# A change to a kernel

A Trainium2 kernel in raw Bass. Each change is traced through the code before it is run; then its result is given, and at the end why.

## The inputs

From the reference program:

~~~python
kernel_name = 'mk_xattn_ffn_d1_seqx_r8_9b7b0c'
~~~

The reference program's inputs, by name, type and shape:

~~~text
x: float32 [64, 64, 128]
ctx_1024: float32 [64, 64, 128]
mask_BxS2_bf1: bool [64, 64]
L0_xattn_Wq: float32 [1024, 128]
L0_xattn_Wk: float32 [1024, 128]
L0_xattn_Wv: float32 [1024, 128]
L0_xattn_Wo: float32 [128, 1024]
L0_xattn_bo: float32 [128]
L0_ffn_gate_w: float32 [16, 128]
L0_ffn_w_gate: float32 [16, 128, 64]
L0_ffn_w_up: float32 [16, 128, 64]
L0_ffn_w_down: float32 [16, 64, 128]
L0_ffn_ws_gate: float32 [128, 64]
L0_ffn_ws_up: float32 [128, 64]
L0_ffn_ws_down: float32 [64, 128]
~~~

## The kernel

This version passes the check below. Parts that the changes do not touch are left out, as marked.

~~~python
from contextlib import ExitStack
import concourse.bass as bass
from concourse import mybir
F32 = mybir.dt.float32
F32R = mybir.dt.float32r
BF16 = mybir.dt.bfloat16
ALU = mybir.AluOpType
ACT = mybir.ActivationFunctionType
AX_X = mybir.AxisListType.X
P = 128
HEADS = 16
HD = 64
SEQ = 64
EXPERTS = 16
# ... lines 15 to 19 left out
def at_least(eng, sem, value):
    if isinstance(value, int) and value <= 0:
        return
    eng.wait_ge(sem, value)
def xattn_moe_kernel(nc, x, ctx_in, mask, Wq, Wk, Wv, Wo, bo, gate_w, w_gate, w_up, w_down,
                     ws_gate, ws_up, ws_down, out):
    batches = x.shape[0]
    PAIRS = batches // 2
    BODIES = PAIRS // 4
    GROUPS = PAIRS // 2
    GT = 2 * P
    BLOCKS = EXPERTS // 2 + 1
    QUADS = PAIRS // 4
    LAG = 3
    QT = 4 * P
    x_tiles = x.rearrange("(t b) s d -> (t b s) d", b=2).rearrange("(t p) d -> p t d", p=P)
    out_tiles = out.rearrange("(t b) s d -> (t b s) d", b=2).rearrange("(t p) d -> p t d", p=P)
    with ExitStack() as stack:
        def sb(name, shape, dt=F32):
            return stack.enter_context(nc.sbuf_tensor(name, shape, dt))
        def sem(name):
            return stack.enter_context(nc.semaphore(name))
        bank = [stack.enter_context(nc.psum_tensor(f"bank{i}", [P, 512], F32)) for i in range(8)]
        rot = bank[0:3]
# ... lines 44 to 49 stand in the diff
        r_lo = sb("r_lo", [P, 2, HEADS, GT], F32R)
        pt_hi = sb("pt_hi", [P, 8, P], F32R)
        pt_lo = sb("pt_lo", [P, 8, P], F32R)
        probs = sb("probs", [P, HEADS, SEQ])
        craw = sb("craw", [P, 2, 4, P])
# ... lines 55 to 61 left out
        m_hi = sb("m_hi", [P, HEADS, P], F32R)
        m_lo = sb("m_lo", [P, HEADS, P], F32R)
        b_hi = sb("b_hi", [P, HEADS, P], F32R)
        b_lo = sb("b_lo", [P, HEADS, P], F32R)
# ... lines 66 to 69 left out
        maskb = sb("maskb", [P, PAIRS, SEQ], BF16)
        tri = sb("tri", [P, SEQ])
        ident = sb("ident", [P, P])
        ident_b = sb("ident_b", [P, P], BF16)
        mask_u8 = sb("mask_u8", [2, PAIRS, SEQ], mask.dtype)
        half_of = sb("half_of", [2, P], BF16)
        bo_col = sb("bo_col", [P, 1])
        gw_row = sb("gw_row", [EXPERTS, P])
        gw_t = sb("gw_t", [P, EXPERTS])
# ... lines 79 to 86 left out
        mean2 = sb("mean2", [P, PAIRS, 1])
        var_eps2 = sb("var_eps2", [P, PAIRS, 1])
        rstd2 = sb("rstd2", [P, PAIRS, 1])
        minus_half = sb("minus_half", [P, 1, 1])
        row_max = sb("row_max", [P, HEADS])
        row_sum = sb("row_sum", [P, HEADS])
        nan_probe = sb("nan_probe", [P, HEADS])
        inv_raw = sb("inv_raw", [P, HEADS])
        inv = sb("inv", [P, HEADS])
        score = sb("score", [P, 4, EXPERTS + 8])
        best = sb("best", [P, 4, 8])
        taken = sb("taken", [P, 4, 8])
        marked = sb("marked", [P, 4, EXPERTS + 8])
        best_sum = sb("best_sum", [P, 4, 1])
        best_inv = sb("best_inv", [P, 4, 1])
        picked = sb("picked", [P, 4, EXPERTS])
# ... lines 103 to 118 stand in the diff
        sg = keys_flat[:, 4096:5632].rearrange("p (n t) -> p n t", n=3)
        hid = keys_flat[:, 5632:8192].rearrange("p (n t) -> p n t", n=5)
        place = lambda n: n % 4 if n < BLOCKS - 1 else 4
        y_t = craw_flat[:, 0:QT]
        out_sb = craw_flat[:, QT:2 * QT].rearrange("p (n d) -> p n d", n=4)
        logit_fix, logit, logit_inv, logit_silu = [
            xn[:].rearrange("p k e -> p (k e)")[:, 64 * k:64 * k + 64].rearrange("p (t e) -> p t e", e=EXPERTS)
            for k in range(4)]
        wd_hi = m_hi[:, 0:BLOCKS, :]
        wd_lo = m_lo[:, 0:BLOCKS, :]
# ... lines 129 to 134 left out
        probs_flat = probs[:].rearrange("p h k -> p (h k)")
        x2_f = probs_flat[:, 0:QT]
        xn2 = probs_flat[:, QT:2 * QT].rearrange("p (n d) -> p n d", n=4)
        flat3 = lambda ap: ap.rearrange("p n d -> p (n d)")
        ffn_parts = [(flat3(wg_hi[:]), flat3(wg_lo[:]), wg_raw), (flat3(wu_hi[:]), flat3(wu_lo[:]), wu_raw),
# ... lines 140 to 145 stand in the diff
        sel_made, mask_neg_made = sem("sel_made"), sem("mask_neg_made")
        m_done, m_hi_made, m_lo_made = sem("m_done"), sem("m_hi_made"), sem("m_lo_made")
        wot_done, wot_copied = sem("wot_done"), sem("wot_copied")
        b_done, b_hi_made, b_lo_made = sem("b_done"), sem("b_hi_made"), sem("b_lo_made")
        mask_spread, mask_made = sem("mask_spread"), sem("mask_made")
        ctx_hi_made, ctx_lo_made = sem("ctx_hi_made"), sem("ctx_lo_made")
        ct_done, ct_hi_made, ct_lo_made = sem("ct_done"), sem("ct_hi_made"), sem("ct_lo_made")
        keys_done, keys_copied = sem("keys_done"), sem("keys_copied")
        ln_step, var_made, rstd_made = sem("ln_step"), sem("var_made"), sem("rstd_made")
        xn_made, xt_done, xt_copied = sem("xn_made"), sem("xt_done"), sem("xt_copied")
        scores_done, max_made, shifted, exp_made = sem("scores_done"), sem("max_made"), sem("shifted"), sem("exp_made")
        sum_made, inv_step, inv_made, probs_made = sem("sum_made"), sem("inv_step"), sem("inv_made"), sem("probs_made")
        pt_done, pt_hi_made, pt_lo_made = sem("pt_done"), sem("pt_hi_made"), sem("pt_lo_made")
        pv_done, r_hi_made, r_lo_made = sem("pv_done"), sem("r_hi_made"), sem("r_lo_made")
        attn_done, attn_copied, attn_turned, x2_made = sem("attn_done"), sem("attn_copied"), sem("attn_turned"), sem("x2_made")
        ffn_hi_made, ffn_lo_made = sem("ffn_hi_made"), sem("ffn_lo_made")
        gwt_done, gwt_copied = sem("gwt_done"), sem("gwt_copied")
        sel_f_made = sem("sel_f_made")
        ln2_step, var2_made, rstd2_made = sem("ln2_step"), sem("var2_made"), sem("rstd2_made")
        xn2_made, x2t_done = sem("xn2_made"), sem("x2t_done")
        x2_hi_made, x2_f_made, x2_lo_made = sem("x2_hi_made"), sem("x2_f_made"), sem("x2_lo_made")
        logit_done, logit_step, logit_made, silu_of_logit = sem("logit_done"), sem("logit_step"), sem("logit_made"), sem("silu_of_logit")
        top_step, route_made, route_turned, route_copied = sem("top_step"), sem("route_made"), sem("route_turned"), sem("route_copied")
        fill_made, route_step = sem("fill_made"), sem("route_step")
        gate_done, up_done, silu_made, hid_made = sem("gate_done"), sem("up_done"), sem("silu_made"), sem("hid_made")
        prod_made, hid_hi_made, hid_lo_made = sem("prod_made"), sem("hid_hi_made"), sem("hid_lo_made")
        y_done, y_copied, y_turned, out_made, out_stored = sem("y_done"), sem("y_copied"), sem("y_turned"), sem("out_made"), sem("out_stored")
        block = stack.enter_context(nc.Block())
        def once(bank_):
            return bank_[:].rearrange("p (b a k) -> p b a k", a=2, k=SEQ)[:, :, 0, :]
        @block.sync
        def _(sp):
            def load_ctx(group, parity):
                for half in range(2):
# ... lines 180 to 196 stand in the diff
                        continue
                    group = 2 * i + parity
                    sp.wait_ge(ctx_lo_made, group + 1)
                    sp.wait_ge(ct_done, group + 1)
                    load_ctx(group + 2, parity)
            with sp.Fori(0, BODIES - 1) as i:
                body(i, False)
            sp.wait_ge(scores_done, 2 * (PAIRS - 2))
            sp.dma_start(wg_raw[:, 0:1024].rearrange("p (e m) -> p e m", m=MID),
                         w_gate.rearrange("e h m -> h e m")).then_inc(ffn_in, 16)
            sp.dma_start(wg_raw[:, 1024:1088], ws_gate).then_inc(ffn_in, 16)
            sp.dma_start(wg_raw[:, 1088:1152], ws_up).then_inc(ffn_in, 16)
            sp.dma_start(wu_raw.rearrange("p (e m) -> p e m", m=MID),
                         w_up.rearrange("e h m -> h e m")).then_inc(ffn_in, 16)
            sp.dma_start(wd_raw[:, 0:1024].rearrange("p (n d) -> p n d", d=P),
                         w_down.rearrange("(n a) m d -> (a m) n d", a=2)).then_inc(ffn_in, 16)
            sp.dma_start(wd_raw[0:MID, 1024:1152], ws_down).then_inc(ffn_in, 16)
            with sp.Fori(0, QUADS) as quad:
                sp.wait_ge(out_made, quad + 1)
                sp.dma_start(out_tiles[:, bass.ds(4 * quad, 4), :], out_sb).then_inc(out_stored, 16)
            sp.wait_ge(out_stored, 16 * QUADS)
        @block.gpsimd
        def _(pool):
# ... lines 220 to 224 left out
            step(nc.gpsimd.memset(ident[:], 0.0))
            step(nc.gpsimd.affine_select(out=ident[:], in_=ident[:], compare_op=ALU.not_equal, fill=1.0,
                                         base=0, pattern=[[-1, P]], channel_multiplier=1))
            nc.gpsimd.tensor_copy(ident_b[:], ident[:]).then_inc(consts_made, 1)
            step(nc.gpsimd.memset(tri[:], 0.0))
            for half in range(2):
                rows = tri[half * SEQ:(half + 1) * SEQ, :]
                nc.gpsimd.affine_select(out=rows, in_=rows, compare_op=ALU.is_ge, fill=MASKED, base=0,
                                        pattern=[[-1, SEQ]], channel_multiplier=1).then_inc(consts_made, 1)
            step(nc.gpsimd.memset(half_of[:], 1.0))
            step(nc.gpsimd.affine_select(out=half_of[:], in_=half_of[:], compare_op=ALU.is_ge, fill=0.0,
                                         base=0, pattern=[[1, P]], channel_multiplier=-SEQ))
            nc.gpsimd.affine_select(out=half_of[:], in_=half_of[:], compare_op=ALU.is_ge, fill=0.0,
                                    base=SEQ - 1, pattern=[[-1, P]], channel_multiplier=SEQ).then_inc(consts_made, 1)
            def split_ctx(group, parity, round_):
                at_least(pool, pv_done, 8 * (group - 1))
# ... lines 241 to 247 left out
            def normalise(pair):
                pool.wait_ge(inv_made, pair + 1)
                for half in range(2):
                    heads = slice(8 * half, 8 * half + 8)
                    nc.gpsimd.tensor_tensor(probs[:, heads, :], probs[:, heads, :],
# ... lines 253 to 287 left out
            def spread_ones():
# ... lines 289 to 291 left out
                for first_row in (0, EXPERTS):
# ... lines 293 to 318 left out
            def quad_body(quad, first, last):
                for n in range(BLOCKS):
# ... lines 321 to 323 left out
                    if n == 4 and first:
# ... lines 325 to 332 left out
                quad_body(quad, False, False)
            quad_body(QUADS - 1, False, True)
        @block.tensor
        def _(pe):
            def three(out_, a_hi, a_lo, b_hi_, b_lo_, start=True, stop=True):
# ... lines 338 to 374 stand in the diff
                    last = nc.tensor.transpose(rot[1][:, b * P:(b + 1) * P], craw[:, parity, b, :], ident[:])
                last.then_inc(ct_done, 1)
            def turn_x(group, into):
                pe.wait_ge(xn_made, group + 1)
                for k in range(2):
                    last = nc.tensor.transpose(into[:, k * P:(k + 1) * P], xn[:, k, :], ident[:])
                last.then_inc(xt_done, 1)
            def project_keys(j, into):
                for a in range(2):
                    h = 2 * j + a
                    last = three(into[:, a * GT:(a + 1) * GT], m_hi[:, h, :], m_lo[:, h, :], ct_hi[:], ct_lo[:])
                last.then_inc(keys_done, 1)
            def scores(pair, s):
                parity, r = s // 2, s % 2
                group = (pair - r) // 2 if isinstance(pair, int) else None
                for half in range(2):
                    at_least(pe, shifted, 2 * (pair - 1) + half + 1)
                    seen = maskb[:, bass.ds(pair, 1), :].to_broadcast([P, 8, SEQ])
                    nc.tensor.matmul(score_bank[half][:], ident_b[:], seen, start=True, stop=False,
                                     skip_group_check=True)
                    for b in range(2):
                        col = r * P + b * SEQ
                        last = nc.tensor.matmul(score_bank[half][b * SEQ:(b + 1) * SEQ, :],
                                                xt[:, parity, col:col + SEQ],
                                                keys[:, parity, 8 * half:8 * half + 8, col:col + SEQ],
                                                start=False, stop=True, skip_group_check=True)
                    last.then_inc(scores_done, 1)
            def turn_probs(pair, v, into):
                pe.wait_ge(probs_made, 2 * pair + v + 1)
                for k in range(4):
                    src = probs[:, 8 * v + 2 * k:8 * v + 2 * k + 2, :].rearrange("p h k -> p (h k)")
                    last = nc.tensor.transpose(into[:, k * P:(k + 1) * P], src, ident[:])
                last.then_inc(pt_done, 1)
            def probs_by_ctx(pair, s, b):
                parity, r = s // 2, s % 2
                for part in range(3):
                    w = c_lo if part == 1 else c_hi
                    m = pt_lo if part == 2 else pt_hi
                    for h2 in range(2):
                        if part == 0:
                            at_least(pe, r_lo_made, 4 * pair + 2 * b + h2 - 1)
                        rows = slice(h2 * SEQ, (h2 + 1) * SEQ)
                        last = nc.tensor.matmul(pv_bank[h2][:], w[rows, parity, 2 * r + b, :],
                                                m[rows, :, b * SEQ:(b + 1) * SEQ],
                                                start=(part == 0), stop=(part == 2))
                        if part == 2:
                            last.then_inc(pv_done, 1)
            def add_heads(group, parity, heads):
                for h in heads:
                    last = three(acc[:, 0:GT], b_hi[:, h, :], b_lo[:, h, :], r_hi[:, parity, h, :],
                                 r_lo[:, parity, h, :], start=(h == 0), stop=(h == HEADS - 1))
                if heads[-1] == HEADS - 1:
                    last.then_inc(attn_done, 1)
            def turn_attn(group, into):
                pe.wait_ge(attn_copied, group + 1)
                for k in range(2):
                    last = nc.tensor.transpose(into[:, k * P:(k + 1) * P], attn_t[:, k * P:(k + 1) * P], ident[:])
                last.then_inc(attn_turned, 1)
            gate_bank, up_bank, spread_bank, misc = bank[0:2], bank[2:4], bank[4:6], bank[6]
            def turn_x2(quad, into):
                pe.wait_ge(xn2_made, quad + 1)
                for k in range(4):
                    last = nc.tensor.transpose(into[:, k * P:(k + 1) * P], xn2[:, k, :], ident[:])
                last.then_inc(x2t_done, 1)
            def logits(quad, into):
                pe.wait_ge(x2_f_made, quad + 1)
                for k in range(4):
                    last = nc.tensor.matmul(into[:, k * EXPERTS:(k + 1) * EXPERTS], x2_f[:, k * P:(k + 1) * P],
                                            gw_t[:], start=True, stop=True)
                last.then_inc(logit_done, 1)
            def turn_route(quad, into):
                pe.wait_ge(route_made, quad + 1)
                at_least(pe, out_made, quad - 1)
                for k in range(4):
# ... lines 449 to 477 stand in the diff
                    group = 2 * i + parity
                    last_group = last and parity == 1
                    if not (last and s == 3):
                        if r == 0:
                            at_least(pe, keys_copied, 8 * group + 8)
                        else:
                            pe.wait_ge(xt_copied, group + 2)
                            pe.wait_ge(keys_copied, 8 * (group + 1) + 8)
                        scores(pair + 1, (s + 1) % 4)
                    at_least(pe, pt_lo_made, 2 * pair)
                    if r == 0:
                        if not last_group:
                            pe.wait_ge(keys_copied, 8 * (group + 1) + 3)
                        turn_probs(pair, 0, rot[0])
                        if not last_group:
                            pe.wait_ge(keys_copied, 8 * (group + 1) + 4)
                        turn_probs(pair, 1, rot[1])
                    else:
                        if not last_group:
                            pe.wait_ge(keys_copied, 8 * (group + 1) + 8)
                        else:
                            at_least(pe, x2_made, group - 2)
# ... lines 500 to 503 left out
                    after_first = not (first and parity == 0)
                    if after_first:
                        if r == 0:
                            pe.wait_ge(r_lo_made, 8 * group)
                            at_least(pe, attn_copied, group - 1)
# ... lines 509 to 512 left out
                        project_keys(5, rot[0])
                    if r == 1 and not last:
                        pe.wait_ge(ct_lo_made, group + 3)
                        project_keys(0, rot[1])
                        pe.wait_ge(pt_lo_made, 2 * pair + 1)
                        project_keys(1, rot[2])
# ... lines 519 to 524 stand in the diff
                    if r == 0 and not last_group:
                        project_keys(6, rot[1])
                        pe.wait_ge(keys_copied, 8 * (group + 1) + 5)
                        project_keys(7, rot[2])
                        pe.wait_ge(keys_copied, 8 * (group + 1) + 6)
                        turn_x(group + 1, rot[0])
                        if not last:
                            pe.wait_ge(keys_copied, 8 * (group + 1) + 7)
                            turn_ctx(group + 2, parity, i + 1)
                    if r == 1 and not last:
                        project_keys(2, rot[0])
                        pe.wait_ge(keys_copied, 8 * (group + 2) + 1)
                        project_keys(3, rot[1])
                    if r == 1 and not first:
                        pe.wait_ge(keys_copied, 8 * (group + 2) + 2) if not last else pe.wait_ge(pt_lo_made, 2 * pair + 1)
                        turn_attn(group - 2, rot[2])
                    if after_first:
                        add_heads(group - 1, 1 - parity, range(8 * r + 4, 8 * r + 8))
# ... lines 543 to 550 stand in the diff
                body(i, False, False)
            body(BODIES - 1, False, True)
            pe.wait_ge(x2_f_made, 1)
            turn_attn(GROUPS - 2, rot[1])
            def rest_of_attention():
                pe.wait_ge(r_lo_made, 4 * PAIRS)
                pe.wait_ge(attn_copied, GROUPS - 1)
                add_heads(GROUPS - 1, 1, range(HEADS))
            def up(quad, n):
# ... lines 560 to 563 left out
                if n < BLOCKS - 1:
                    at_least(pe, prod_made, step_no - 1 if n > 1 else step_no - 2)
                if isinstance(quad, int) and quad == 0 and n == 1:
                    pe.wait_ge(x2_made, GROUPS - 1)
                if n == BLOCKS - 1:
                    at_least(pe, hid_made, 8 * quad + n - 1)
# ... lines 570 to 574 left out
                at_least(pe, hid_made, 8 * quad + n - 1)
                three(up_bank[q][:], wu_hi[:, n, :], wu_lo[:, n, :], hi, lo)
            def spread(quad, n):
                q = n % 2
                if n == 0:
                    pe.wait_ge(route_copied, quad + 1)
                    pe.wait_ge(sel_made, 1)
                    at_least(pe, prod_made, BLOCKS * quad)
                nc.tensor.matmul(spread_bank[q][:], sel[:, n, :], route_t, start=True, stop=True
                                 ).then_inc(up_done, 1)
            def down(quad, n):
                rows = P if n < BLOCKS - 1 else MID
                if n == 0:
                    at_least(pe, y_copied, quad)
# ... lines 589 to 592 left out
                last = three(acc[:], wd_hi[0:rows, n, :], wd_lo[0:rows, n, :], hid_hi[0:rows, place(n)],
# ... lines 594 to 596 left out
            def quad_body(quad, first, last):
                for n in range(BLOCKS):
                    if n == 0:
                        pe.wait_ge(x2_lo_made, quad + 1)
                    if first and n == 1:
# ... lines 602 to 605 left out
                    if first and n == 0:
                        rest_of_attention()
                        up(quad, 1)
                        turn_route(0, score_bank[1])
                    elif n == 0:
                        turn_route(quad, misc)
# ... lines 612 to 615 left out
                    elif not first:
# ... lines 617 to 619 left out
                    if n == 1 and not last:
                        turn_x2(quad + 1, misc)
                    if n == 2 and not last:
                        logits(quad + 1, misc)
                    if n == 5 and not first:
                        turn_y(quad - 1, last)
            def continue_first(quad):
                pe.wait_ge(r_lo_made, 4 * PAIRS)
                turn_x2(quad + 1, misc)
                turn_attn(GROUPS - 1, acc[:, GT:2 * GT])
            def turn_y(quad, last):
# ... lines 631 to 633 left out
                for k in range(4):
                    ins = nc.tensor.transpose(misc[:, k * P:(k + 1) * P], y_t[:, k * P:(k + 1) * P], ident[:])
                ins.then_inc(y_turned, 1)
            pe.wait_ge(ffn_lo_made, 2)
            pe.wait_ge(pt_lo_made, 2 * PAIRS)
# ... lines 639 to 641 left out
            quad_body(QUADS - 1, False, True)
            for n in range(BLOCKS - LAG, BLOCKS):
                down(QUADS - 1, n)
            pe.wait_ge(out_made, QUADS - 1)
            turn_y(QUADS - 1, True)
# ... lines 647 to 662 stand in the diff
            def x_t(group, parity, src):
                act.wait_ge(xt_done, group + 1)
                at_least(act, scores_done, 4 * (group - 1))
                copy(xt[:, parity, :], src[:, 0:GT]).then_inc(xt_copied, 1)
            def keys_out(group, parity, j, src):
                act.wait_ge(keys_done, 8 * group + j + 1)
                if j == 0:
                    at_least(act, scores_done, 4 * (group - 1))
                copy(keys[:, parity, 2 * j:2 * j + 2, :].rearrange("p h t -> p (h t)"), src[:]
                     ).then_inc(keys_copied, 1)
            def exponentials(pair, half):
                act.wait_ge(shifted, 2 * pair + half + 1)
                part = probs[:, 8 * half:8 * half + 8, :]
                nc.scalar.activation(part, part, ACT.Exp, scale=HD ** -0.5).then_inc(exp_made, 1)
            def probs_t_high(pair, v, src):
                act.wait_ge(pt_done, 2 * pair + v + 1)
                if v == 0:
                    at_least(act, pv_done, 4 * pair)
                copy(pt_hi[:, 4 * v:4 * v + 4, :].rearrange("p h q -> p (h q)"), src[:]).then_inc(pt_hi_made, 1)
            def r_high(pair, s, b):
                parity, r = s // 2, s % 2
                for h2 in range(2):
                    act.wait_ge(pv_done, 4 * pair + 2 * b + h2 + 1)
                    col = r * P + b * SEQ
                    dst = r_hi[:, parity, :, col:col + SEQ].rearrange("p (n a) q -> p n a q", a=2)[:, :, h2, :]
                    copy(dst, pv_bank[h2][:].rearrange("p (n q) -> p n q", q=SEQ)).then_inc(r_hi_made, 1)
            def attn_out(group):
                act.wait_ge(attn_done, group + 1)
                at_least(act, attn_turned, group)
                nc.scalar.activation(attn_t[:], acc[:, 0:GT], ACT.Identity, bias=bo_col[:, 0:1]
# ... lines 693 to 709 stand in the diff
                copy(x2_f, src[:]).then_inc(x2_f_made, 1)
            def weight_high(k):
                hi, lo, raw = ffn_parts[k]
                act.wait_ge(ffn_in, 16 * 6)
                copy(hi, raw).then_inc(ffn_hi_made, 1)
            def body(i, first, last):
                for s in range(4):
# ... lines 717 to 719 left out
                    if r == 0 and not (first and parity == 0) and not (first and parity == 1):
# ... lines 721 to 727 left out
                    for j in range(4):
# ... lines 729 to 736 left out
                        if j < 2 and not (last and s == 3):
                            exponentials(pair + 1, j)
# ... lines 739 to 750 left out
            gate_bank, spread_bank = bank[0:2], bank[4:6]
# ... lines 752 to 754 left out
            def route_out(quad, src):
                act.wait_ge(route_turned, quad + 1)
                copy(route_t, src[0:2 * EXPERTS, :]).then_inc(route_copied, 1)
            def silu(quad, n):
# ... lines 759 to 761 left out
                at_least(act, prod_made, step_no - 2)
# ... lines 763 to 765 left out
            def hid_high(quad, n):
# ... lines 767 to 773 left out
                copy(hid_hi[0:rows, place(n)], hid[0:rows, place(n)]).then_inc(hid_hi_made, 1)
            def y_out(quad):
                act.wait_ge(y_done, quad + 1)
                copy(y_t, acc[:]).then_inc(y_copied, 1)
            def quad_body(quad, first, last):
                for n in range(BLOCKS):
                    if n == LAG and not first:
                        y_out(quad - 1)
                    silu(quad, n)
                    if first and n == 0:
                        attn_out(GROUPS - 1)
                        route_out(0, score_bank[1])
                    elif n == 0:
                        route_out(quad, misc)
                    if n == 1 and not last:
                        x2_high(quad + 1, misc)
                    if n > 0:
                        hid_high(quad, n - 1)
                    elif not first:
# ... lines 793 to 795 left out
            act.wait_ge(pv_done, 4 * PAIRS)
            act.wait_ge(sel_f_made, 1)
            copy(sel, sel_f).then_inc(sel_made, 1)
# ... lines 799 to 804 left out
            quad_body(QUADS - 1, False, True)
            hid_high(QUADS - 1, BLOCKS - 1)
            y_out(QUADS - 1)
        @block.vector
        def _(dve):
# ... lines 810 to 816 stand in the diff
                dve.wait_ge(sem_, value)
                nc.vector.memset(wait_cell[:], 0.0)
            def statistics(group):
                for k in range(2):
                    tile = flat(xall[:, bass.ds(2 * group + k, 1), :])
                    last = nc.vector.bn_stats(stats[:, k, :], tile)
                last.then_inc(ln_step, 1)
                wait_before(ln_step, 2 * group + 1)
                for k in range(2):
                    last = nc.vector.bn_aggr(mean_var[:, k, :], stats[:, k, :])
                last.then_inc(ln_step, 1)
                dve.wait_ge(ln_step, 2 * group + 2)
                nc.vector.tensor_scalar(var_eps[:, 0:2, :], mean_var[:, 0:2, 1:2], LN_EPS, None, ALU.add
                                        ).then_inc(var_made, 1)
            def layer_norm(group):
                dve.wait_ge(rstd_made, group + 1)
                at_least(dve, xt_done, group)
                for k in range(2):
                    tile = flat(xall[:, bass.ds(2 * group + k, 1), :])
# ... lines 836 to 857 stand in the diff
                dve.wait_ge(ct_hi_made, group + 1)
                sub(ct_lo[:].rearrange("p (b k) -> p b k", k=SEQ), once(rot[1]),
                    ct_hi[:].rearrange("p (b k) -> p b k", k=SEQ)).then_inc(ct_lo_made, 1)
            def maximum(pair, half):
                dve.wait_ge(scores_done, 2 * pair + half + 1)
                nc.vector.tensor_reduce(row_max[:, 8 * half:8 * half + 8],
                                        score_bank[half][:].rearrange("p (h k) -> p h k", k=SEQ), AX_X, ALU.max
                                        ).then_inc(max_made, 1)
            def shift(pair, half):
                heads = slice(8 * half, 8 * half + 8)
                dve.wait_ge(max_made, 2 * pair + half + 1)
                if half == 0:
                    at_least(dve, pt_done, 2 * pair)
                sub(probs[:, heads, :], score_bank[half][:].rearrange("p (h k) -> p h k", k=SEQ),
                    row_max[:, heads].unsqueeze(2).to_broadcast([P, 8, SEQ])).then_inc(shifted, 1)
            def sums(pair):
                for half in range(2):
                    heads = slice(8 * half, 8 * half + 8)
                    dve.wait_ge(exp_made, 2 * pair + half + 1)
                    nc.vector.tensor_reduce(row_sum[:, heads], probs[:, heads, :], AX_X, ALU.add
# ... lines 878 to 882 left out
                at_least(dve, probs_made, 2 * pair)
                nc.vector.scalar_tensor_tensor(inv[:], nan_probe[:], 0.0, inv_raw[:], ALU.mult, ALU.add
                                               ).then_inc(inv_made, 1)
            def probs_t_low(pair, v, src):
                dve.wait_ge(pt_hi_made, 2 * pair + v + 1)
                part = slice(4 * v, 4 * v + 4)
                sub(flat(pt_lo[:, part, :]), src[:], flat(pt_hi[:, part, :])).then_inc(pt_lo_made, 1)
            def r_low(pair, s, b):
                parity, r = s // 2, s % 2
                col = r * P + b * SEQ
                for h2 in range(2):
                    dve.wait_ge(r_hi_made, 4 * pair + 2 * b + h2 + 1)
                    pick = lambda t: t[:, parity, :, col:col + SEQ].rearrange("p (n a) q -> p n a q", a=2)[:, :, h2, :]
                    sub(pick(r_lo), pv_bank[h2][:].rearrange("p (n q) -> p n q", q=SEQ), pick(r_hi)
                        ).then_inc(r_lo_made, 1)
            def add_attn(group, src):
                dve.wait_ge(attn_turned, group + 1)
                tiles = xall[:, bass.ds(2 * group, 2), :]
                nc.vector.tensor_tensor(tiles, src[:, 0:GT].rearrange("p (t d) -> p t d", d=P), tiles, ALU.add
                                        ).then_inc(x2_made, 1)
            def statistics2(group):
                wait_before(x2_made, group + 1)
                for k in range(2):
                    last = nc.vector.bn_stats(stats2[:, k, :], flat(xall[:, bass.ds(2 * group + k, 1), :]))
# ... lines 907 to 915 left out
            def layer_norm2(quad):
                at_least(dve, x2t_done, quad)
                for k in range(4):
                    last = nc.vector.tensor_scalar(xn2[:, k, :], flat(xall[:, bass.ds(4 * quad + k, 1), :]),
                                                   flat(mean2[:, bass.ds(4 * quad + k, 1), :]),
# ... lines 921 to 927 stand in the diff
            for half in range(2):
# ... lines 929 to 934 stand in the diff
                    pair, parity, r = 4 * i + s, s // 2, s % 2
                    group = 2 * i + parity
                    more = not (last and s == 3)
                    if more:
                        maximum(pair + 1, 0)
# ... lines 940 to 943 left out
                    if last and s == 3:
                        dve.wait_ge(pt_done, 2 * PAIRS)
# ... lines 946 to 954 left out
                    if r == 1 and not first:
                        add_attn(group - 2, rot[2])
                    if r == 1 and not last:
                        layer_norm(group + 2)
                    r_low(pair, s, 1)
                    if r == 0 and not last:
                        statistics(group + 2)
# ... lines 962 to 967 stand in the diff
            up_bank, spread_bank, misc = bank[2:4], bank[4:6], bank[6]
            dve.wait_ge(fill_made, 4)
            def fix_logits(quad, src):
                z = src[:, 0:4 * EXPERTS].rearrange("p (t e) -> p t e", e=EXPERTS)
                dve.wait_ge(logit_done, quad + 1)
                nc.vector.tensor_scalar(logit_fix[:], z, 0.0, 1e-20, ALU.is_equal, ALU.mult).then_inc(logit_step, 1)
                dve.wait_ge(logit_step, 2 * quad + 1)
                at_least(dve, silu_of_logit, quad)
# ... lines 976 to 979 left out
            def pick_experts(quad):
# ... lines 981 to 983 left out
                real = score[:, :, 0:EXPERTS]
# ... lines 985 to 992 left out
            def mark_experts(quad):
                t0 = 8 * quad
                real = score[:, :, 0:EXPERTS]
# ... lines 996 to 1002 left out
                nc.vector.scalar_tensor_tensor(picked[:], marked[:, :, 0:EXPERTS], -3.0, real, ALU.is_lt, ALU.mult
                                               ).then_inc(top_step, 1)
                dve.wait_ge(top_step, t0 + 8)
            def split_route(quad):
                nc.vector.scalar_tensor_tensor(route[:], picked[:], TOP_SCALE,
                                               best_inv[:].to_broadcast([P, 4, EXPERTS]), ALU.mult, ALU.mult
                                               ).then_inc(route_step, 1)
                dve.wait_ge(route_step, 2 * quad + 1)
                at_least(dve, route_turned, quad)
                nc.vector.tensor_copy(route2[:, :, 0:EXPERTS], route[:]).then_inc(route_step, 1)
                dve.wait_ge(route_step, 2 * quad + 2)
                sub(route2[:, :, EXPERTS:2 * EXPERTS], route[:], route2[:, :, 0:EXPERTS]).then_inc(route_made, 1)
            def product(quad, n):
                step_no = BLOCKS * quad + n
                dve.wait_ge(silu_made, step_no + 1)
                at_least(dve, hid_lo_made, step_no - 3)
# ... lines 1019 to 1028 left out
            def add_experts(quad):
                dve.wait_ge(y_turned, quad + 1)
                at_least(dve, out_stored, 16 * quad)
                nc.vector.tensor_tensor(out_sb, misc[:].rearrange("p (t d) -> p t d", d=P),
                                        xall[:, bass.ds(4 * quad, 4), :], ALU.add).then_inc(out_made, 1)
# ... lines 1034 to 1084 left out
~~~

## The check

Each version is built for the chip and then run in the instruction-level simulator with its race detector on. The run must end, and the outputs must be finite and agree with the reference within bounds. A version can fail by a data race, a semaphore race, a deadlock, NaN or inf, wrong values, a read of memory that it has not written, or a refusal by the build. The simulator fills memory that was never written with NaN and refuses most reads of bytes that still belong to an earlier tile. The race detector takes semaphore waits and drains, with what follows from them, as order. Queue order serves between TensorE's matmuls and transposes, except in the row-tile case below; on another engine it does not order a compute instruction's write after an earlier compute instruction's read, whatever the distance. It also counts as data races, when nothing orders them, two engines on one PSUM bank and 32-partition quadrant, reads included; two matmuls from different row tiles of one tiling mode into one bank and quadrant; and two Pool instructions in which different Q7 cores both read or both write the same 16 partitions, the cores being counted from each operand's start partition. A wait on an engine's compute instruction covers its earlier compute instructions. Most reads of SBUF or PSUM bytes last written under another tensor's name are refused, padding included.

## Change 1, to the kernel above

~~~diff
--- before.py
+++ after.py
@@ -44,6 +44,7 @@
         score_bank = bank[3:5]
         pv_bank = bank[5:7]
         acc = bank[7]
+        b_bank = [pv_bank[0], pv_bank[1], acc, pv_bank[0]]
         xall = sb("xall", [P, PAIRS, P])
         keys = sb("keys", [P, 2, HEADS, GT])
         r_hi = sb("r_hi", [P, 2, HEADS, GT], F32R)
@@ -103,16 +104,16 @@
         route = sb("route", [P, 4, EXPERTS])
         route2 = sb("route2", [P, 4, 2 * EXPERTS], F32R)
         keys_flat = keys[:].rearrange("p a h t -> p (a h t)")
-        wq_s = keys_flat[0:HD, 0:2048].rearrange("p (h e) -> p h e", h=HEADS)
-        wk_s = keys_flat[0:HD, 2048:4096].rearrange("p (h e) -> p h e", h=HEADS)
-        wv_s = keys_flat[0:HD, 4096:6144].rearrange("p (h e) -> p h e", h=HEADS)
-        wo_t = keys_flat[0:HD, 6144:8192].rearrange("p (h e) -> p h e", h=HEADS)
-        mask_neg = keys_flat[0:2, 0:1024].bitcast(BF16).rearrange("b (t k) -> b t k", k=SEQ)
+        by_two = lambda ap: ap.rearrange("p (n e) -> p n e", e=P)
+        wq_s, wk_s, wo_s = by_two(keys_flat[:, 0:1024]), by_two(keys_flat[:, 1024:2048]), keys_flat[:, 2048:3072]
+        late_x = xall[:, PAIRS // 2:PAIRS, :].rearrange("p t d -> p (t d)")
+        wv_s, wo_t = by_two(late_x[:, 0:1024]), by_two(late_x[:, 1024:2048])
+        mask_neg = probs[:].rearrange("p h k -> p (h k)")[0:2, :].bitcast(BF16).rearrange("b (t k) -> b t k", k=SEQ)
+        of_head = lambda w, h: w[(h % 2) * HD:(h % 2 + 1) * HD, h // 2, :]
         craw_flat = craw[:].rearrange("p a b e -> p (a b e)")
         sel_f = craw_flat[0:2 * EXPERTS, :].rearrange("p (n r) -> p n r", n=8)
         sel = pt_lo[0:2 * EXPERTS]
         route_t = pt_hi[0:2 * EXPERTS, 0:4, :].rearrange("p n t -> p (n t)")
-        wo_s = probs[:].rearrange("p h k -> p (h k)")
         wg_raw = keys_flat[:, 0:1152]
         wu_raw = keys_flat[:, 1152:2176]
         wd_raw = keys_flat[:, 2176:3328]
@@ -140,6 +141,7 @@
                      (flat3(wd_hi[:, 0:8, :]), flat3(wd_lo[:, 0:8, :]), wd_raw[:, 0:1024]),
                      (wd_hi[0:MID, 8, :], wd_lo[0:MID, 8, :], wd_raw[0:MID, 1024:1152])]
         wk_in, wo_in, x_first_in, x_rest_in = sem("wk_in"), sem("wo_in"), sem("x_first_in"), sem("x_rest_in")
+        x_late_in = sem("x_late_in")
         wv_in, mask_in, small_in, ffn_in = sem("wv_in"), sem("mask_in"), sem("small_in"), sem("ffn_in")
         ctx_landed = [sem("ctx_even_in"), sem("ctx_odd_in")]
         pool_step, consts_made = sem("pool_step"), sem("consts_made")
@@ -180,17 +182,17 @@
                     sp.dma_start(craw[half * SEQ:(half + 1) * SEQ, parity],
                                  ctx_in[bass.ds(4 * group, 4)].rearrange("b k e -> k b e")
                                  ).then_inc(ctx_landed[parity], 16)
-            sp.dma_start(wq_s, Wq.rearrange("(h d) e -> d h e", d=HD)).then_inc(wk_in, 16)
-            sp.dma_start(wk_s, Wk.rearrange("(h d) e -> d h e", d=HD)).then_inc(wk_in, 16)
+            sp.dma_start(wk_s, Wk.rearrange("(n p) e -> p n e", p=P)).then_inc(wk_in, 16)
+            sp.dma_start(wq_s, Wq.rearrange("(n p) e -> p n e", p=P)).then_inc(wk_in, 16)
+            load_ctx(0, 0)
             sp.dma_start(wo_s, Wo).then_inc(wo_in, 16)
-            sp.dma_start(wv_s, Wv.rearrange("(h d) e -> d h e", d=HD)).then_inc(wv_in, 16)
-            load_ctx(0, 0)
-            sp.dma_start(xall[:, 0:4, :], x_tiles[:, 0:4, :]).then_inc(x_first_in, 16)
+            sp.dma_start(wv_s, Wv.rearrange("(n p) e -> p n e", p=P)).then_inc(wv_in, 16)
             load_ctx(1, 1)
-            sp.dma_start(mask_u8[:], mask.rearrange("(t b) k -> b t k", b=2)).then_inc(mask_in, 16)
             sp.dma_start(bo_col[:], bo.rearrange("(d a) -> d a", a=1)).then_inc(small_in, 16)
             sp.dma_start(gw_row[:], gate_w).then_inc(small_in, 16)
-            sp.dma_start(xall[:, 4:PAIRS, :], x_tiles[:, 4:PAIRS, :]).then_inc(x_rest_in, 16)
+            sp.dma_start(xall[:, 4:PAIRS // 2, :], x_tiles[:, 4:PAIRS // 2, :]).then_inc(x_rest_in, 16)
+            sp.wait_ge(b_done, 4)
+            sp.dma_start(xall[:, PAIRS // 2:PAIRS, :], x_tiles[:, PAIRS // 2:PAIRS, :]).then_inc(x_late_in, 16)
             def body(i, last):
                 for parity in range(2):
                     if last:
@@ -338,37 +340,18 @@
                 nc.tensor.matmul(out_, a_hi, b_hi_, start=start, stop=False)
                 nc.tensor.matmul(out_, a_lo, b_hi_, start=False, stop=False)
                 return nc.tensor.matmul(out_, a_hi, b_lo_, start=False, stop=stop)
+            pe.wait_ge(consts_made, 4)
+            pe.wait_ge(mask_neg_made, 1)
+            for c in range(4):
+                nc.tensor.matmul(bank[c][:], half_of[:],
+                                 mask_neg.rearrange("b t k -> b (t k)")[:, 512 * c:512 * c + 512],
+                                 start=True, stop=True).then_inc(mask_spread, 1)
             pe.wait_ge(wk_in, 32)
             for c in range(4):
-                for j in range(4):
-                    h = 4 * c + j
-                    last = nc.tensor.matmul(bank[c][:, j * P:(j + 1) * P], wk_s[:, h, :], wq_s[:, h, :],
-                                            start=True, stop=True)
+                for h in range(4 * c, 4 * c + 4):
+                    last = nc.tensor.matmul(bank[4 + c][:, (h % 4) * P:(h % 4 + 1) * P], of_head(wk_s, h),
+                                            of_head(wq_s, h), start=True, stop=True)
                 last.then_inc(m_done, 1)
-            pe.wait_ge(wo_in, 16)
-            pe.wait_ge(consts_made, 4)
-            for c in range(4):
-                for j in range(4):
-                    h = 4 * c + j
-                    last = nc.tensor.transpose(bank[4 + c][0:HD, j * P:(j + 1) * P],
-                                               wo_s[:, h * HD:(h + 1) * HD], ident[:])
-                last.then_inc(wot_done, 1)
-            pe.wait_ge(wv_in, 16)
-            for c in range(4):
-                pe.wait_ge(m_lo_made, c + 1)
-                pe.wait_ge(wot_copied, c + 1)
-                for j in range(4):
-                    h = 4 * c + j
-                    last = nc.tensor.matmul(bank[c][:, j * P:(j + 1) * P], wv_s[:, h, :], wo_t[:, h, :],
-                                            start=True, stop=True)
-                last.then_inc(b_done, 1)
-            pe.wait_ge(mask_neg_made, 1)
-            for c in range(4):
-                nc.tensor.matmul(bank[4 + c][:], half_of[:],
-                                 mask_neg.rearrange("b t k -> b (t k)")[:, 512 * c:512 * c + 512],
-                                 start=True, stop=True).then_inc(mask_spread, 1)
-            pe.wait_ge(b_lo_made, 4)
-            pe.wait_ge(mask_made, 4)
             def turn_ctx(group, parity, round_):
                 pe.wait_ge(ctx_landed[parity], 32 * (round_ + 1))
                 for b in range(4):
@@ -449,29 +432,49 @@
                     last = nc.tensor.transpose(into[0:2 * EXPERTS, k * P:(k + 1) * P],
                                                route2[:, k, :].bitcast(F32), ident[:])
                 last.then_inc(route_turned, 1)
-            pe.wait_ge(small_in, 32)
-            nc.tensor.transpose(misc[:, 0:EXPERTS], gw_row[:], ident[0:EXPERTS, 0:EXPERTS]).then_inc(gwt_done, 1)
+            pe.wait_ge(mask_made, 2)
             turn_ctx(0, 0, 0)
             turn_x(0, rot[0])
+            pe.wait_ge(wo_in, 16)
+            for c in range(2):
+                pe.wait_ge(mask_made, 3 + c)
+                for n in range(4):
+                    k = 4 * c + n
+                    last = nc.tensor.transpose(bank[2 + c][:, n * P:(n + 1) * P], wo_s[:, k * P:(k + 1) * P],
+                                               ident[:])
+                last.then_inc(wot_done, 1)
             pe.wait_ge(ct_lo_made, 1)
             for j in range(8):
+                if j == 0:
+                    pe.wait_ge(wot_copied, 1)
                 if j == 1:
                     pe.wait_ge(xt_copied, 1)
-                if j == 2:
-                    pe.wait_ge(ct_lo_made, 1)
+                if j % 2 == 0:
+                    pe.wait_ge(m_lo_made, j // 2 + 1)
                 at_least(pe, keys_copied, j - 2)
                 project_keys(j, rot[(j + 2) % 3])
+            pe.wait_ge(small_in, 32)
+            nc.tensor.transpose(score_bank[1][:, 0:EXPERTS], gw_row[:], ident[0:EXPERTS, 0:EXPERTS]
+                                ).then_inc(gwt_done, 1)
             pe.wait_ge(keys_copied, 6)
             turn_ctx(1, 1, 0)
+            pe.wait_ge(keys_copied, 8)
+            pe.wait_ge(wot_copied, 2)
+            pe.wait_ge(gwt_copied, 1)
+            scores(0, 0)
             pe.wait_ge(ct_lo_made, 2)
             project_keys(0, rot[1])
-            pe.wait_ge(keys_copied, 7)
             project_keys(1, rot[2])
-            pe.wait_ge(keys_copied, 8)
             project_keys(2, rot[0])
-            scores(0, 0)
             pe.wait_ge(keys_copied, 9)
             project_keys(3, rot[1])
+            pe.wait_ge(wv_in, 16)
+            for c in range(4):
+                at_least(pe, b_lo_made, c - 2)
+                for h in range(4 * c, 4 * c + 4):
+                    last = nc.tensor.matmul(b_bank[c][:, (h % 4) * P:(h % 4 + 1) * P], of_head(wv_s, h),
+                                            of_head(wo_t, h), start=True, stop=True)
+                last.then_inc(b_done, 1)
             def body(i, first, last):
                 for s in range(4):
                     pair, parity, r = 4 * i + s, s // 2, s % 2
@@ -519,6 +522,8 @@
                     pe.wait_ge(pt_lo_made, 2 * pair + 2)
                     if r == 0:
                         pe.wait_ge(ctx_lo_made, group + 1)
+                    if first and s == 0:
+                        pe.wait_ge(b_lo_made, 4)
                     probs_by_ctx(pair, s, 0)
                     if last and s == 3:
                         turn_x2(0, rot[1])
@@ -543,8 +548,6 @@
                     if last and s == 3:
                         pe.wait_ge(shifted, 2 * PAIRS)
                         logits(0, score_bank[0])
-                    if first and s == 0:
-                        pe.wait_ge(gwt_copied, 1)
                     probs_by_ctx(pair, s, 1)
             body(0, True, False)
             with pe.Fori(1, BODIES - 1) as i:
@@ -647,16 +650,14 @@
         @block.scalar
         def _(act):
             copy = lambda dst, src: nc.scalar.activation(dst, src, ACT.Copy)
+            act.dma_start(mask_u8[:], mask.rearrange("(t b) k -> b t k", b=2)).then_inc(mask_in, 16)
+            act.dma_start(xall[:, 0:4, :], x_tiles[:, 0:4, :]).then_inc(x_first_in, 16)
             for c in range(4):
                 act.wait_ge(m_done, c + 1)
-                copy(m_hi[:, 4 * c:4 * c + 4, :].rearrange("p h e -> p (h e)"), bank[c][:]).then_inc(m_hi_made, 1)
-            for c in range(4):
-                act.wait_ge(wot_done, c + 1)
-                copy(wo_t[:, 4 * c:4 * c + 4, :].rearrange("p h e -> p (h e)"),
-                     bank[4 + c][0:HD, :]).then_inc(wot_copied, 1)
-            for c in range(4):
+                copy(m_hi[:, 4 * c:4 * c + 4, :].rearrange("p h e -> p (h e)"), bank[4 + c][:]).then_inc(m_hi_made, 1)
+            def b_high(c):
                 act.wait_ge(b_done, c + 1)
-                copy(b_hi[:, 4 * c:4 * c + 4, :].rearrange("p h e -> p (h e)"), bank[c][:]).then_inc(b_hi_made, 1)
+                copy(b_hi[:, 4 * c:4 * c + 4, :].rearrange("p h e -> p (h e)"), b_bank[c][:]).then_inc(b_hi_made, 1)
             def ctx_t_high(group):
                 act.wait_ge(ct_done, group + 1)
                 copy(ct_hi[:].rearrange("p (b k) -> p b k", k=SEQ), once(rot[1])).then_inc(ct_hi_made, 1)
@@ -693,17 +694,22 @@
                                      ).then_inc(attn_copied, 1)
             ctx_t_high(0)
             x_t(0, 0, rot[0])
+            for c in range(2):
+                act.wait_ge(wot_done, c + 1)
+                copy(wo_t[:, 4 * c:4 * c + 4, :].rearrange("p n e -> p (n e)"), bank[2 + c][:]).then_inc(wot_copied, 1)
             for j in range(8):
                 keys_out(0, 0, j, rot[(j + 2) % 3])
+            misc = bank[6]
+            act.wait_ge(gwt_done, 1)
+            copy(gw_t[:], score_bank[1][:, 0:EXPERTS]).then_inc(gwt_copied, 1)
             ctx_t_high(1)
             for j in range(4):
                 keys_out(1, 1, j, rot[(j + 1) % 3])
-            exponentials(0, 0)
-            exponentials(0, 1)
+                if j >= 2:
+                    exponentials(0, j - 2)
+            for c in range(4):
+                b_high(c)
             act.wait_ge(small_in, 32)
-            misc = bank[6]
-            act.wait_ge(gwt_done, 1)
-            copy(gw_t[:], misc[:, 0:EXPERTS]).then_inc(gwt_copied, 1)
             def x2_high(quad, src):
                 act.wait_ge(x2t_done, quad + 1)
                 copy(x2_hi[:, bass.ds(quad, 1), :].rearrange("p a t -> p (a t)"), src[:]).then_inc(x2_hi_made, 1)
@@ -810,7 +816,6 @@
             sub = lambda dst, a, b: nc.vector.tensor_tensor(dst, a, b, ALU.subtract)
             flat = lambda ap: ap.rearrange("p a b -> p (a b)")
             dve.wait_ge(mask_in, 16)
-            dve.wait_ge(m_done, 4)
             nc.vector.tensor_scalar(mask_neg, mask_u8[:], -1.0, -MASKED, ALU.add, ALU.mult
                                     ).then_inc(mask_neg_made, 1)
             def wait_before(sem_, value):
@@ -836,22 +841,19 @@
                     last = nc.vector.tensor_scalar(xn[:, k, :], tile, mean_var[:, k, 0:1], rstd[:, k, :],
                                                    ALU.subtract, ALU.mult)
                 last.then_inc(xn_made, 1)
-            dve.wait_ge(x_first_in, 16)
-            statistics(0)
-            layer_norm(0)
-            for c in range(4):
+            def m_low(c):
                 dve.wait_ge(m_hi_made, c + 1)
                 part = slice(4 * c, 4 * c + 4)
-                sub(flat(m_lo[:, part, :]), bank[c][:], flat(m_hi[:, part, :])).then_inc(m_lo_made, 1)
-            for c in range(4):
+                sub(flat(m_lo[:, part, :]), bank[4 + c][:], flat(m_hi[:, part, :])).then_inc(m_lo_made, 1)
+            def b_low(c):
                 dve.wait_ge(b_hi_made, c + 1)
                 part = slice(4 * c, 4 * c + 4)
-                sub(flat(b_lo[:, part, :]), bank[c][:], flat(b_hi[:, part, :])).then_inc(b_lo_made, 1)
+                sub(flat(b_lo[:, part, :]), b_bank[c][:], flat(b_hi[:, part, :])).then_inc(b_lo_made, 1)
             dve.wait_ge(consts_made, 4)
             for c in range(4):
                 dve.wait_ge(mask_spread, c + 1)
                 nc.vector.tensor_tensor(maskb[:, 8 * c:8 * c + 8, :],
-                                        bank[4 + c][:].rearrange("p (t k) -> p t k", k=SEQ),
+                                        bank[c][:].rearrange("p (t k) -> p t k", k=SEQ),
                                         tri[:].unsqueeze(1).to_broadcast([P, 8, SEQ]), ALU.add
                                         ).then_inc(mask_made, 1)
             def ctx_t_low(group):
@@ -921,7 +923,14 @@
                                                    flat(rstd2[:, bass.ds(4 * quad + k, 1), :]),
                                                    ALU.subtract, ALU.mult)
                 last.then_inc(xn2_made, 1)
+            dve.wait_ge(x_first_in, 16)
+            statistics(0)
+            m_low(0)
+            layer_norm(0)
+            m_low(1)
             ctx_t_low(0)
+            m_low(2)
+            m_low(3)
             statistics(1)
             layer_norm(1)
             ctx_t_low(1)
@@ -929,6 +938,8 @@
                 maximum(0, half)
                 shift(0, half)
             sums(0)
+            for c in range(4):
+                b_low(c)
             dve.wait_ge(x_rest_in, 16)
             def body(i, first, last):
                 for s in range(4):
@@ -962,6 +973,7 @@
                     if r == 1 and not first and not (last and s == 3):
                         statistics2(group - 2)
             body(0, True, False)
+            dve.wait_ge(x_late_in, 16)
             with dve.Fori(1, BODIES - 1) as i:
                 body(i, False, False)
             body(BODIES - 1, False, True)
~~~

### Trace

1. The hunks, in order.
- `b_bank` names banks 5, 6, 7, 5.
- `wq_s`, `wk_s`, `wo_s` become [128, 8, 128] or [128, 1024] views of `keys_flat[:, 0:3072]`; `wv_s`, `wo_t` move into the late half of `xall`; `mask_neg` moves into `probs`; `of_head` picks partitions 0-63 or 64-127 by `h % 2`.
- New semaphore `x_late_in`.
- SP: loads reordered; the late `xall` load waits on `b_done >= 4`.
- PE head: the mask spread goes to banks 0-3, the M matmuls to banks 4-7; the Wo, B and `mask_made`/`b_lo_made` waits leave.
- PE prologue: Wo transposes into banks 2-3, gate transpose into `score_bank[1]` (bank 4), `scores(0, 0)` earlier, B matmuls into `b_bank`.
- PE body: adds `b_lo_made >= 4`, drops `gwt_copied`.
- ACT: issues the mask and first-x DMAs; copies follow the new banks; `b_high`.
- DVE: drops `m_done >= 4`; `m_low`, `b_low` are reordered; adds the `x_late_in` wait.

2. Shapes. Four spreads of 512 mask columns give PAIRS = 2048/64 = 32, which agrees with `8 * c + 8` for c up to 3. `late_x` is 16 × 128 = 2048 fp32 columns, exactly `wv_s` plus `wo_t`. `mask_neg` is 1024 fp32 columns read as 2048 bf16, or [2, 32, 64]. In `"(n p) e -> p n e"`, weight row 64h + d lands at n = h // 2, p = 64(h % 2) + d, which is what `of_head` selects. All views stay under their tensor's own name, and SBUF does not grow.

3. Mask spread. DVE writes `mask_neg` after `mask_in >= 16`; the removed `m_done` wait guarded `wq_s`, which no longer shares those bytes. PE waits on `consts_made >= 4` and `mask_neg_made >= 1` and writes banks 0-3. DVE reads bank c after `mask_spread >= c + 1`. `shift(0, 0)` later overwrites `probs`; it follows `max_made`, hence `scores_done`, a PE instruction after the spreads. That closes the reuse of `probs`.

4. The M matmuls, run by hand for c = 0 after `wk_in >= 32`. The line is `nc.tensor.matmul(bank[4 + c][:, (h % 4) * P:(h % 4 + 1) * P], of_head(wk_s, h), of_head(wq_s, h), start=True, stop=True)`.
- h = 0: operands on partitions 0-63, K = 64, output bank 4, columns 0-127, partitions 0-127.
- h = 1: operands on partitions 64-127, K = 64, output bank 4, columns 128-255, partitions 0-127.
- h = 2: partitions 0-63, bank 4, columns 256-383.
- h = 3: partitions 64-127, bank 4, columns 384-511; this one increments `m_done`.
For c = 1, 2, 3 the pattern repeats in banks 5, 6, 7.

5. Are h = 0 and h = 1 different row tiles, and does anything order them? The Trainium skill, "TensorE: Matmul & The Clock Gate", states that the row position of a tile comes from the partition where `lhsT` and `rhs` start, and that matmuls in distinct row groups run concurrently. So h = 0 is row tile 0 and h = 1 is row tile 64, both with 64 rows and 128 columns, one tiling mode. Both write all four quadrants of bank 4. The Trainium skill, "PSUM — Partial Sum Buffer", states that different row tiles cannot access one bank at the same time, that software must synchronise them, and that disjoint columns do not help. Between the four matmuls of the inner loop stands no wait and no drain; the only increment is on the last. The check excludes row tiles from queue order and counts this pair as a race. Before the change every operand was `keys_flat[0:HD, ...]`, row tile 0 throughout. `probs_by_ctx`, which alternates `rows`, sends each half to its own `pv_bank[h2]`; the new loop does not separate them. The pair h = 0, h = 1 is an unordered conflict on bank 4, on every schedule.

6. Could the build stop earlier? The operands are fp32 in SBUF, both start at partition 0 or both at 64, and the output starts at partition 0 with 128 columns inside one bank. The DMAs from ACT are plain copies with equal dtypes (`mask_u8` takes `mask.dtype`). The Wo transposes are now 128 × 128 fp32, with `ident[:]`. No printed operand is illegal. Whether the builder itself refuses alternating row tiles in one bank, the Trainium skill does not say.

7. Can the run reach step 4? The spreads need `consts_made` from Pool's first instructions and `mask_neg_made` from DVE's first, which needs ACT's first DMA. `wk_in` reaches 32 from SP's first two DMAs. None of these waits on PE, so the M matmuls issue.

8. Banks 0-3 afterwards. `mask_made >= 2` frees banks 0 and 1 for `turn_ctx(0, 0, 0)` and `turn_x(0, rot[0])`. `mask_made >= 3 + c` frees banks 2 and 3 for the Wo transposes. `project_keys(0, rot[2])` waits on `wot_copied >= 1`. `scores(0, 0)` writes banks 3 and 4 after `wot_copied >= 2` and `gwt_copied >= 1`. The gate transpose into bank 4 follows `m_lo_made >= 4` at j = 6, which covers DVE's and ACT's reads of banks 4-7.

9. `keys` overwriting the weights. `keys_out(0, 0, 0)` writes flat columns 0-511, then up to 4095, over `wq_s`, `wk_s`, `wo_s`. It waits on `keys_done >= 1`, a PE instruction after the M matmuls and the Wo transposes, so their reads are covered.

10. The moved `scores(0, 0)` and the dropped waits. `keys_copied >= 8` now precedes `project_keys(0..2)` of group 1 and covers the old values 7 and 8. `ct_lo_made >= 2` frees `rot[1]`.

11. The B matmuls. c = 0, 1, 2 write banks 5, 6, 7; c = 3 reuses bank 5 after `b_lo_made >= 1`. `of_head(wv_s, h)` and `of_head(wo_t, h)` alternate between partitions 0 and 64 within one bank, again with no wait: the same conflict as step 5, met later. As for deadlock, `b_low(0)` follows `sums(0)`, which needs `exp_made`; ACT's exponentials follow `keys_out(1, 1, 2)` and `keys_out(1, 1, 3)`, produced by PE before B, so the chain resolves.

12. The late x load. `b_done >= 4` covers PE's reads of `wv_s` and `wo_t`, and through `wot_copied >= 2` ACT's writes. Tiles 16 onward are first read by `statistics(8)`, inside DVE's loop after `x_late_in >= 16`. `b_lo_made >= 4` guards `pv_bank` before the first `probs_by_ctx`. Where `add_heads` first touches `acc` is later in PE order; lines 519-521 lie outside the printed part.

13. Weighing. The first fault met is in the M loop: matmuls h = 0 and h = 1, from row tiles 0 and 64, write bank 4 with no wait between them, on every schedule. The B loop repeats it later. The other new accesses close on printed waits. The run is expected to stop with a data race on PSUM bank 4.

Verdict before the run: it fails with a data race (chance of passing: 5 in 100).

### Result

The version failed with a data race.

~~~text
PsumBankConflict: PSUM bank conflict (core 0): PE WRITE(bank4) and the earlier PE WRITE(bank4) both use PSUM bank 4, partitions 0-31, and nothing orders them: the earlier instruction is PE instruction #5 and engine PE is only synchronized with PE instructions through #0. PSUM collision: two Tensor Engine matmuls from different row tiles (stationary operands at SBUF partitions 0 and 64, tiling mode 64x128) write the same PSUM bank quadrant (partitions 0-127 and 0-127) without ordering. The PE array runs different row tiles of one tiling mode concurrently; on trn2 this is NRT error 1004 (PSUM_COLLISION) at 4 or more fp32 columns per matmul and silently wrong sums at 1-2 columns.
Prior Instruction I-368 :  PE Matmult wait:S[wk_in]>=32 out=[dt.float32@bank4_set:[[512, 128], [1, 128]]] in=[dt.float32@keys_set:[[8192, 64], [1, 128]], dt.float32@keys_set+1024:[[8192, 64], [1, 128]]] start_tensor_calc=True stop_tensor_calc=True tile_size=(64, 128) tile_position=(0, 0) 
Current Instruction I-369 :  PE Matmult out=[dt.float32@bank4_set+128:[[512, 128], [1, 128]]] in=[dt.float32@keys_set+524288:[[8192, 64], [1, 128]], dt.float32@keys_set+525312:[[8192, 64], [1, 128]]] start_tensor_calc=True stop_tensor_calc=True tile_size=(64, 128) tile_position=(64, 0) 
~~~

## Trying a fix

Step 5 found this: I-368 and I-369 are h = 0 and h = 1, at SBUF partitions 0 and 64 in mode 64x128, both in bank 4; step 11 names the B twin. Each bank needs heads of one parity, with copies and the `m_lo_made` waits following.

~~~diff
--- before.py
+++ after.py
@@ -111,4 +111,6 @@
         mask_neg = probs[:].rearrange("p h k -> p (h k)")[0:2, :].bitcast(BF16).rearrange("b (t k) -> b t k", k=SEQ)
         of_head = lambda w, h: w[(h % 2) * HD:(h % 2 + 1) * HD, h // 2, :]
+        heads_in = lambda c: range(8 * (c // 2) + c % 2, 8 * (c // 2) + 8, 2)
+        of_bank = lambda t, c: t[:, 8 * (c // 2):8 * (c // 2) + 8, :].rearrange("p (n a) e -> p n a e", a=2)[:, :, c % 2, :]
         craw_flat = craw[:].rearrange("p a b e -> p (a b e)")
         sel_f = craw_flat[0:2 * EXPERTS, :].rearrange("p (n r) -> p n r", n=8)
@@ -349,6 +351,6 @@
             pe.wait_ge(wk_in, 32)
             for c in range(4):
-                for h in range(4 * c, 4 * c + 4):
-                    last = nc.tensor.matmul(bank[4 + c][:, (h % 4) * P:(h % 4 + 1) * P], of_head(wk_s, h),
+                for h in heads_in(c):
+                    last = nc.tensor.matmul(bank[4 + c][:, (h // 2 % 4) * P:(h // 2 % 4 + 1) * P], of_head(wk_s, h),
                                             of_head(wq_s, h), start=True, stop=True)
                 last.then_inc(m_done, 1)
@@ -450,6 +452,6 @@
                 if j == 1:
                     pe.wait_ge(xt_copied, 1)
-                if j % 2 == 0:
-                    pe.wait_ge(m_lo_made, j // 2 + 1)
+                if j % 4 == 0:
+                    pe.wait_ge(m_lo_made, j // 2 + 2)
                 at_least(pe, keys_copied, j - 2)
                 project_keys(j, rot[(j + 2) % 3])
@@ -472,6 +474,6 @@
             for c in range(4):
                 at_least(pe, b_lo_made, c - 2)
-                for h in range(4 * c, 4 * c + 4):
-                    last = nc.tensor.matmul(b_bank[c][:, (h % 4) * P:(h % 4 + 1) * P], of_head(wv_s, h),
+                for h in heads_in(c):
+                    last = nc.tensor.matmul(b_bank[c][:, (h // 2 % 4) * P:(h // 2 % 4 + 1) * P], of_head(wv_s, h),
                                             of_head(wo_t, h), start=True, stop=True)
                 last.then_inc(b_done, 1)
@@ -655,8 +657,8 @@
             for c in range(4):
                 act.wait_ge(m_done, c + 1)
-                copy(m_hi[:, 4 * c:4 * c + 4, :].rearrange("p h e -> p (h e)"), bank[4 + c][:]).then_inc(m_hi_made, 1)
+                copy(of_bank(m_hi, c), by_two(bank[4 + c][:])).then_inc(m_hi_made, 1)
             def b_high(c):
                 act.wait_ge(b_done, c + 1)
-                copy(b_hi[:, 4 * c:4 * c + 4, :].rearrange("p h e -> p (h e)"), b_bank[c][:]).then_inc(b_hi_made, 1)
+                copy(of_bank(b_hi, c), by_two(b_bank[c][:])).then_inc(b_hi_made, 1)
             def ctx_t_high(group):
                 act.wait_ge(ct_done, group + 1)
@@ -844,10 +846,8 @@
             def m_low(c):
                 dve.wait_ge(m_hi_made, c + 1)
-                part = slice(4 * c, 4 * c + 4)
-                sub(flat(m_lo[:, part, :]), bank[4 + c][:], flat(m_hi[:, part, :])).then_inc(m_lo_made, 1)
+                sub(of_bank(m_lo, c), by_two(bank[4 + c][:]), of_bank(m_hi, c)).then_inc(m_lo_made, 1)
             def b_low(c):
                 dve.wait_ge(b_hi_made, c + 1)
-                part = slice(4 * c, 4 * c + 4)
-                sub(flat(b_lo[:, part, :]), b_bank[c][:], flat(b_hi[:, part, :])).then_inc(b_lo_made, 1)
+                sub(of_bank(b_lo, c), by_two(b_bank[c][:]), of_bank(b_hi, c)).then_inc(b_lo_made, 1)
             dve.wait_ge(consts_made, 4)
             for c in range(4):
~~~

Each bank now takes four heads from one row tile. Bank 5 changes tile only across waits: `m_lo_made` before B, `b_lo_made >= 1` before c = 3, and `b_lo_made >= 4` before the first `probs_by_ctx`. `project_keys(0)` needs `m_lo_made >= 2`, which DVE reaches before `ctx_t_low(0)`; `project_keys(4)` needs 4, reached right after it, so no wait cycle appears. The strided head views resemble `r_high`. The remaining risk is a second fault in the reordered prologue or in a left-out line. Chance of passing: 80 in 100.

The patched version passed the check.

The pass confirms that no unordered row-tile pair is left in the M and B loops, and that the order closes without deadlock; no chip ran it. It cures the fault: each loop keeps its banks (4 to 7 for M; 5, 6, 7, 5 for B), and only the heads are regrouped by parity. `project_keys(4)` now waits for `m_lo_made` 4 instead of 3; the stronger wait at j = 0 adds nothing, as `ct_lo_made >= 1` already follows `m_low(1)`. No run tested the B hunks alone.

## Why change 1 failed

The rule, from the Trainium skill, "PSUM — Partial Sum Buffer": different row tiles of one tiling mode must not write one bank and quadrant at once, and software must keep them apart. Before the change every operand of both loops was `keys_flat[0:HD, ...]`, one row tile, so queue order sufficed.

A chip would be harmed: at 128 columns per matmul, that page gives error 1004.

The trace in hindsight. Step 5 decided it. The result settles step 6's doubt: the build accepted the kernel. Step 11's second fault was not reached in the failing run, and the patched version removes it with `heads_in(c)`.

Step 8 holds: at j = 6 the failing version's wait is `m_lo_made >= 4`, since 6 // 2 + 1 = 4. Step 12 is false at "lines 519-521 lie outside the printed part": lines 519 to 524 stand in the diff, and the nearest left-out lines before them are 509 to 512.

Step 12's placing of `statistics(8)` in the loop follows from the printed `statistics(group + 2)` at group 6. Its placing of the first `add_heads` rested partly on left-out lines, but the passing run met no fault there.

To carry over. When a change moves matmul operands to other start partitions, as here to 0 and 64, list the row tile and the output's bank and quadrants for each matmul: two row tiles of one tiling mode need different PSUM banks, different 32-partition quadrants, or a semaphore wait or drain between them; disjoint columns do not help.
